# A change to a kernel

A Trainium2 kernel in raw Bass. Each change is traced through the code before it is run; then its result is given, and at the end why.

## The inputs

From the reference program:

~~~python
kernel_name = 'mk_prb_d2_jaxref_r8_d4d57d'
~~~

The reference program's inputs, by name, type and shape:

~~~text
L0_attn_X: float32 [8, 256, 128]
L0_attn_ln_g: float32 [128]
L0_attn_ln_b: float32 [128]
L0_attn_W_up1: float32 [256, 128]
L0_attn_conv_w: float32 [256, 1, 4]
L0_attn_conv_b: float32 [256]
L0_attn_W_ll: float32 [288, 256]
L0_attn_b_ll: float32 [288]
L0_attn_A_log: float32 [256, 16]
L0_attn_W_up2: float32 [256, 128]
L0_attn_W_down: float32 [128, 256]
L0_attn_b_down: float32 [128]
L0_ffn_Wr: float32 [128, 8]
L0_ffn_W1: float32 [8, 128, 512]
L0_ffn_b1: float32 [8, 512]
L0_ffn_W2: float32 [8, 512, 128]
L0_ffn_b2: float32 [8, 128]
L1_attn_Wq: float32 [8, 16, 16]
L1_attn_Wk: float32 [8, 16, 16]
L1_attn_Wv: float32 [8, 16, 16]
L1_attn_W1: float32 [128, 128]
L1_attn_W2: float32 [128, 128]
L1_attn_gn_w: float32 [128]
L1_attn_gn_b: float32 [128]
L1_ffn_Wr: float32 [128, 16]
L1_ffn_br: float32 [16]
L1_ffn_W1: float32 [16, 128, 512]
L1_ffn_b1: float32 [16, 512]
L1_ffn_W2: float32 [16, 512, 128]
L1_ffn_b2: float32 [16, 128]
~~~

## The kernel

This version passes the check below. Parts that the changes do not touch are left out, as marked.

~~~python
from contextlib import ExitStack
import concourse.bass as bass
from concourse import mybir
F32 = mybir.dt.float32
BF16 = mybir.dt.bfloat16
I32 = mybir.dt.int32
U32 = mybir.dt.uint32
ALU = mybir.AluOpType
ACT = mybir.ActivationFunctionType
AX = mybir.AxisListType
P = 128
NB, L = 8, 256
T = NB * L
# ... lines 14 to 16 left out
DI, N, K = 256, 16, 4
NH2 = DI // P
LP = L + K
HID = 512
HC = HID // P
E0, KTOP = 8, (T * 2) // 8
E1 = 16
# ... lines 24 to 30 left out
EPS = 1e-5
ROW1 = P + 2
# ... lines 33 to 38 stand in the diff
    def __call__(self, ins):
        ins.then_inc(self.sem, 1)
# ... lines 41 to 47 left out
    def loop(self, i, per):
        self.start, self.per, self.calls = self.n, per, 0
        self.n = self.start + i * per
# ... lines 51 to 53 left out
def layer_pair(nc, x, cf, mask_d, bits_i, bits_f, cols, conv_t, w_up1, w_up2, w_ll, a_log, a_log_t, w_down,
               wr0, w1_0, w2_0, b2_0, wq, wk, wv, wg, wo, wr1, br1, w1_1, w2_1, b_1, out):
    ctx = ExitStack()
    with ctx:
        def sb(name, shape, dt=F32):
            return ctx.enter_context(nc.sbuf_tensor(name, shape, dt))
        def sem(name):
            return ctx.enter_context(nc.semaphore(name))
        bank = [ctx.enter_context(nc.psum_tensor(f"bank{i}", [P, 512], F32)) for i in range(8)]
        acc = sb("acc", [P, NT, P])
        xnw = sb("xnw", [P, NT, ROW1])
# ... lines 65 to 68 left out
        w1b = sb("w1b", [P, 2, HID])
        w2b = sb("w2b", [P, 2, HC, P])
        xm = sb("xm", [P, NH2, T])
        gate = sb("gate", [P, NH2, T])
        delta = sb("delta", [P, NH2, T])
# ... lines 74 to 85 stand in the diff
        cb = sb("cb", [N, 2, L])
# ... lines 87 to 93 stand in the diff
        cfs = sb("cfs", [P, 129 + 128 + 128 + 128 + 1])
# ... lines 95 to 101 stand in the diff
        ltri = sb("ltri", [P, P], BF16)
        selb = sb("selb", [P, N, P], BF16)
        NCOL = cols.shape[1]
        colv = sb("colv", [P, NCOL])
        nega = sb("nega", [P, NH2, N])
        inva = sb("inva", [P, NH2, N])
# ... lines 108 to 112 left out
        wll = sb("wll", [P, NH2, DI + 2 * N])
        wdn = sb("wdn", [P, NH2, P])
        wr0s = sb("wr0s", [P, E0])
        bn = sb("bn", [P, NT, 12])
# ... lines 117 to 123 stand in the diff
        eqb = early[:, 1280:1280 + P // 2].bitcast(BF16).rearrange("p (t e) -> p t e", e=E0)
        cmpb = cmp3[:, 0, :, :]
# ... lines 126 to 145 left out
        exps = [zf[:, 1024 + CH * c:1024 + CH * (c + 1)] for c in (0, 1)] + [hb[:, CH * c:CH * (c + 1)] for c in range(2, 6)]
        logs, rests = ([arena[:, o + CH * c:o + CH * (c + 1)] for c in range(6)] for o in (4096, 0))
        exps += [w1b[:, a, :] for a in range(2)]
# ... lines 149 to 155 stand in the diff
        hot = [f[:, o:o + NT * P // 2].bitcast(BF16).rearrange("p (t r) -> p t r", t=NT) for f, o in
               [(xnT, 0), (xnT, NT * P // 2), (xnT, 0)] + [(arena, NT * P // 2 * k) for k in range(1, E0 - 2)]]
        w1e = [w1b[:, e % 2, :] if e % 6 < 2 else bdf[:, 1024 * e - 2048:1024 * e - 1536] for e in range(E0)]
        w2e = [w2b[:, e % 2, :, :] if e % 6 < 2 else
               bdf[:, 1024 * e - 1536:1024 * e - 1024].rearrange("p (c d) -> p c d", c=HC) for e in range(E0)]
        staged = [xnT[:, :].rearrange("p (t d) -> p t d", t=NT), xn]
        ye = gate[:, 1, 0:1024].rearrange("p (a q d) -> p a q d", a=2, q=4)
        rows = nc.dram_tensor("token_rows", [T, ROW], F32, kind="Internal").ap()
        moe = [nc.dram_tensor(f"expert_rows{e}", [T, P], F32, kind="Internal").ap() for e in range(E0)]
# ... lines 165 to 170 left out
        wr1s = zs[:, 3 * P:3 * P + E1]
# ... lines 172 to 178 stand in the diff
        xs = xnT[:, 0:8 * ROW1].rearrange("p (k r) -> p k r", k=8)
        ys = w1f[:, 4 * P:8 * P].rearrange("p (k d) -> p k d", k=4)
        xsT = sb("xsT", [P, 2, P])
        w1s = xm[:, 0, 0:2 * HID].rearrange("p (a h) -> p a h", a=2)
        b1t = sb("b1t", [P, E1, HC])
        b1s = sb("b1s", [P, 2, HC])
# ... lines 185 to 191 stand in the diff
        inc8 = sb("inc8", [P, 1, E1], I32)
# ... lines 193 to 213 left out
        smb = xm[:, 0, 5 * L:6 * L].rearrange("p (a d) -> p a d", a=2)
        oT = xm[:, 1, :]
        retT = hbuf[:, 0, :, :].rearrange("p c t -> p (c t)")
        C_LNG, C_LNB, C_CB, C_BD, C_BB, C_BC, C_DN, C_B10, C_GW, C_GB, C_EPS, C_HEAD = 0, 1, 2, 4, 6, 7, 8, 9, 41, 42, 43, 44
# ... lines 218 to 229 stand in the diff
        block = ctx.enter_context(nc.Block())
        def expert_steps(stages):
            for s in range(AHEAD, E0 + 3):
                for lag, f in stages:
                    if 0 <= s - lag < E0:
# ... lines 235 to 240 stand in the diff
            def step(t, u):
                for lag, f in stages:
                    k = t - lag
                    if not isinstance(k, int) or 0 <= k < SLOTT:
# ... lines 245 to 254 left out
        def c_bank(n2):
# ... lines 256 to 261 stand in the diff
            link = Chain(dve, S["dve_link"])
            V = nc.vector
            def bc(ap, n):
                return ap[:, :, None].broadcast_to([P, NT, n])
            def norm_stats(source, nth, q):
                for t in range(4 * q, 4 * q + 4):
                    link.more(V.bn_stats(bn[:, t, 0:6], source[:, t, :]))
                dve.wait_ge(S["dve_link"], link.n)
                for t in range(4 * q, 4 * q + 4):
                    link.more(V.bn_aggr(bn[:, t, 6:8], bn[:, t, 0:6]))
                dve.wait_ge(S["dve_link"], link.n)
                link(V.tensor_scalar(bn[:, 4 * q:4 * q + 4, 8], bn[:, 4 * q:4 * q + 4, 7], EPS, None, ALU.add))
                dve_at[nth, q] = link.n
            def normalize(dst, source, nth, q):
# ... lines 276 to 280 left out
                dve.wait_ge(S["dve_link"], link.n)
# ... lines 282 to 290 left out
            for nth, q, part in ((0, 0, 0), (0, 1, 0), (0, 0, 1), (0, 2, 0), (0, 1, 1), (0, 3, 0), (0, 2, 1), (1, 0, 0),
                                 (0, 3, 1), (1, 1, 0), (1, 0, 1), (1, 2, 0), (1, 1, 1), (1, 3, 0), (1, 2, 1), (1, 3, 1)):
                dst, source = norms[nth]
# ... lines 294 to 356 left out
            dve.sem_inc(S["gates_ready"], 1)
# ... lines 358 to 386 left out
            def last_steps(k):
                for c in (6, 7):
# ... lines 389 to 393 left out
                    elif k == 2:
                        dve.wait_ge(S["sp_free"], c + 1)
                        link.more(V.tensor_tensor(part(c), part(c), rests[c], ALU.subtract))
                    else:
                        add_log(c)
# ... lines 399 to 416 stand in the diff
                dve.sem_inc(S["y_free"], 1)
                V.tensor_tensor(yg[:, par, :, :], yg[:, par, :, :], gate[:, :, bass.ds(b * L, L)], ALU.mult).then_inc(S["yg_ready"], 1)
            iota_ps = bank[7][:, P:2 * P]
            def one_hot(e):
                V.tensor_tensor(hot[e], (iota_ps if e > 2 else iota_p)[:, None, :].broadcast_to([P, NT, P]),
                                place[:, :, e:e + 1].broadcast_to([P, NT, P]), ALU.is_equal).then_inc(S["hot_ready"], 1)
            def indices(e):
                dve.wait_ge(S["cp_ready"], e + 1)
                pair = bank[7][:, 0:8].rearrange("p (q c) -> p q c", c=2)
                link(V.tensor_reduce(idxf, pair, AX.X, ALU.add))
                V.tensor_copy(idx[:, 4 * e:4 * e + 4], idxf).then_inc(S["id_ready"], 1)
            def main(b, par, last=False):
                for s in range(16):
# ... lines 430 to 434 left out
                    dve.wait_ge(S["dw_ready"], b * 16 + s + 1)
# ... lines 436 to 444 left out
                    if not later(b, 1) and s < 12:
                        dve.wait_ge(S["dve_link"], link.n)
                        if s < 4:
                            add_log(2 + s)
                        elif s >= 8:
                            last_steps(s - 8)
                        dve_at["steps"] = link.n
                    if s == 4 and later(b, 1):
# ... lines 453 to 459 stand in the diff
            main(7, 1, True)
            mult(7, 15)
            finish(7, 1)
            dve.sem_inc(S["dve_done"], 1)
# ... lines 464 to 468 left out
                V.tensor_tensor(t, t, bank[YM_BANK[q]][:, :], ALU.add).then_inc(S["dve_done"], 1)
# ... lines 470 to 476 stand in the diff
                link(V.tensor_tensor(y, bank[4 + e % 2][:, :].rearrange("p (q d) -> p q d", q=4),
                                     b2r[:, e, None, :].broadcast_to([P, 4, P]), ALU.add))
                V.tensor_tensor(y, y, xg[e][:, :, P + e:P + e + 1].broadcast_to([P, 4, P]), ALU.mult).then_inc(S["ye_ready"], 1)
            def row_sum(e):
# ... lines 481 to 483 left out
                dve.wait_ge(S["dve_link"], link.n)
                dve.sem_inc(S["row_sum"], 1)
# ... lines 486 to 490 left out
            dve.sem_inc(S["layer0"], 1)
# ... lines 492 to 638 left out
                V.tensor_copy(b1s[:, u % 2, :], b1t[:, bass.ds(e, 1), :].rearrange("p e c -> p (e c)")).then_inc(S["w1_sb"], 1)
# ... lines 640 to 652 left out
                V.tensor_scalar(ys[:, u % 4, :], bank[6 + u % 2][:, 0:P], xs[:, u, P + 1:P + 2], None, ALU.mult).then_inc(S["y_sb"], 1)
# ... lines 654 to 667 left out
            for j in range(4):
                dve.wait_ge(S["y_ps"], SLOTT + j + 1)
                link.more(V.tensor_tensor(acc[:, j:NT:4, :], acc[:, j:NT:4, :],
                                          bank[j][:, :].rearrange("p (c d) -> p c d", c=4), ALU.add))
            dve.wait_ge(S["dve_link"], link.n)
# ... lines 673 to 678 left out
        def _(sp):
# ... lines 680 to 682 left out
            sp.dma_start(ident[:, :], cf[:, 0:P]).then_inc(S["ld_i"], 16)
# ... lines 684 to 691 stand in the diff
                sp.dma_start(dst, src).then_inc(S["ld_w"], 16)
            for dst, src in ((nega[:, :, :], a_log.rearrange("(h p) n -> p h n", p=P)),
# ... lines 694 to 696 left out
                             (abar[:, 0:4, :, :].rearrange("p a b l -> p (a b l)"), cf[:, P + 514:])):
                sp.dma_start(dst, src).then_inc(S["ld_late"], 16)
            def weights(e):
                mid = 1 < e < 6
                if e > 5:
                    sp.wait_ge(S["u_ready"], (e - 5) * HC)
                sp.dma_start(w1e[e], w1_0[e, :, :]).then_inc(S["w_mid" if mid else f"w1_in{e % 2}"], 16)
                if e > 5:
                    sp.wait_ge(S["ye_ready"], e - 5)
                sp.dma_start(w2e[e].rearrange("p c d -> p (c d)"), w2_0[e, :, :]).then_inc(S["w_mid" if mid else f"w2_in{e % 2}"], 16)
            sp.wait_ge(S["norm_ready"], 4)
            sp.dma_start(rows.rearrange("(p t) r -> p t r", p=P)[:, :, 0:P], xn[:, :, :]).then_inc(S["rows_x"], 16)
            sp.wait_ge(S["pool_link"], 4)
            for e in range(E0):
# ... lines 711 to 717 stand in the diff
            sp.wait_ge(S["dw_ready"], 7 * 16)
            for e in range(2, 6):
# ... lines 720 to 726 stand in the diff
                sp.dma_start(dst, src).then_inc(S["ld_late"], 16)
# ... lines 728 to 730 left out
            def resident(q):
                e = slice(4 * q, 4 * q + 4)
                sp.dma_start(w1r[:, e, :], w1_1.rearrange("e p h -> p e h")[:, e, :]).then_inc(S["ld_w1"], 16)
                sp.dma_start(w2r[:, e, :, :].rearrange("p e c d -> p e (c d)"),
                             w2_1.rearrange("e p h -> p e h")[:, e, :]).then_inc(S["ld_w1"], 16)
            def rows_in(e):
# ... lines 737 to 739 left out
                src = moe[e].rearrange("(p t) d -> p t d", p=P)
                if e < E0 - 1:
                    sp.dma_start(staged[e % 2], src).then_inc(S[f"rows_in{e % 2}"], 16)
                else:
                    for q in range(4):
                        sp.dma_start(staged[e % 2][:, 4 * q:4 * q + 4, :], src[:, 4 * q:4 * q + 4, :]).then_inc(S[f"pair_in{q}"], 16)
# ... lines 746 to 779 left out
        def _(pe):
# ... lines 781 to 809 left out
            def count_ties(k):
# ... lines 811 to 813 left out
                else:
                    of, o = (eqb[:, :, :], bank[4][:, 0:P]) if k == 1 else (chb, bank[4][:, P:2 * P])
                    pe.matmul(o[:, 0:P], ltri[:, :], of, start=True, stop=False, skip_group_check=True)
                    for d in range(1, NT):
                        m = pe.matmul(o[:, d * E0:P], onesb[:, :], of[:, 0:NT - d, :], start=False, stop=(d == NT - 1),
                                      skip_group_check=True)
# ... lines 820 to 846 left out
            def down(b, par, last):
                pe.wait_ge(S["yg_ready"], b + 1)
                pe.wait_ge(S["pro_bte"], 8 if last else b + 3)
                for h in range(NH2):
                    m = pe.matmul(M0[:, 0:L], wdn[:, h, :], yg[:, par, h, :], start=(h == 0), stop=(h == NH2 - 1))
                m.then_inc(S["dn_ready"], 1)
            Y_BOTH = 4
            def y_sum(b, s):
                n2, h = s // 2, s % 2
                pe.wait_ge(S["q_ready"], b * 16 + s + 1)
                if s == 0:
                    pe.wait_ge(S["y_free"], b + 1)
                pe.matmul(Y[:, h * L:(h + 1) * L], ident[:, :], zb[:, s % 8, 0, :], start=(s == 0), stop=(s == 15),
                          skip_group_check=True).then_inc(S["p_free"], 1)
# ... lines 861 to 868 stand in the diff
                m.then_inc(S["p_free"], 1)
            def compact(e):
                pe.wait_ge(S["hot_ready"], e + 1)
                if e:
                    pe.wait_ge(S["id_ready"], e)
                else:
                    pe.wait_ge(S["m_evac"], 8)
                for t in range(NT):
                    m = pe.matmul(bank[7][:, 0:8], hot[e][:, t, :], tokp[:, t, e, :, :], start=(t == 0), stop=(t == NT - 1))
                m.then_inc(S["cp_ready"], 1)
            def c_rows(b, par, n2):
                if n2 > 1 or later(b, 1):
                    pe.wait_ge(S["p_ready"], b * 16 + 2 * n2)
                for r in range(2):
                    m = pe.matmul(c_bank(n2)[:, r * L:(r + 1) * L], selb[:, 2 * n2 + r, :], csp[:, par, :], start=True, stop=True)
                m.then_inc(S["cbc_ready"], 1)
            def main(b, par, more):
                first = isinstance(b, int) and b == 0
                for s in range(16):
# ... lines 888 to 901 stand in the diff
                        y_both(s - YLAG)
                    elif s >= YLAG:
                        y_sum(b, s - YLAG)
                    elif not first:
# ... lines 906 to 947 left out
            def steps(j):
# ... lines 949 to 1068 left out
            def scores(b, par):
# ... lines 1070 to 1074 left out
                for r in range(2):
                    for c in range(2):
                        for j in range(4):
                            rows = slice(32 * j, 32 * j + 32)
# ... lines 1079 to 1113 left out
            def hidden_bias():
                pe.wait_ge(S["dve_done"], 10)
                pe.wait_ge(S["ld_b"], 16)
                for c in range(HC):
                    m = pe.transpose(bank[5][:, c * E1:(c + 1) * E1], bias1[:, c * P:(c + 1) * P], ident[0:E1, 0:E1])
# ... lines 1119 to 1125 stand in the diff
                    m = pe.matmul(bank[5][rows, t // 4 * P:(t // 4 + 1) * P], sc[:, t, :], ident[:, :], start=True, stop=True)
                m.then_inc(S["turned_ps"], 1)
            def centred(q):
                pe.wait_ge(S["r_free"], 2 * q + 2)
                if q == 0:
                    pe.wait_ge(S["turned_sb"], 2)
# ... lines 1132 to 1224 left out
            for c in range(4):
                for j in range(4):
                    rows = slice(32 * j, 32 * j + E1)
# ... lines 1228 to 1231 left out
        def _(act):
# ... lines 1233 to 1264 left out
            act.wait_ge(S["dve_link"], dve_at["smax0"])
# ... lines 1266 to 1275 left out
            link(nc.scalar.activation(invat[:, :], invat[:, :], ACT.Copy, scale=-1.0))
            link(nc.scalar.activation(nega[:, :, :], nega[:, :, :], ACT.Copy, scale=-1.0))
            def pro_a(b, par):
                act.wait_ge(S["pro_x"], b + 1)
                if not (isinstance(b, int) and b < 2):
# ... lines 1281 to 1301 stand in the diff
            def pro_b3(b, par):
                act.wait_ge(S["csp_r2"], b + 1)
                nc.scalar.activation(csp[64:64 + N, par, :], cres[:, 1, :], ACT.Copy).then_inc(S["csp_lo"], 1)
            def pro_c(b, par):
                act.wait_ge(S["m_ready"], b + 1)
                if not (isinstance(b, int) and b < 2):
                    act.wait_ge(S["yg_ready"], b - 1)
# ... lines 1309 to 1321 stand in the diff
                act.sem_inc(S["act_past"], 1)
                nc.scalar.activation(ymt[:, bass.ds(b * L, L)], bank[6][:, 0:L], ACT.Identity,
                                     bias=colv[:, C_DN:C_DN + 1]).then_inc(S["dn_evac"], 1)
            def main(b, par, more):
                for s in range(16):
                    n2, h = s // 2, s % 2
                    act.wait_ge(S["ab_free"], b * 16 + s + 1)
                    act.sem_inc(S["act_past"], 1)
                    for r in range(2):
                        n = 2 * n2 + r
# ... lines 1332 to 1341 stand in the diff
                        down_a(b - 2, par)
                    if more:
                        if s == 5:
                            pro_a(b + 1, 1 - par)
                        if s == 10:
# ... lines 1347 to 1352 stand in the diff
                        if s == 1:
# ... lines 1354 to 1363 left out
            def size_parts(j):
                for h in range(NH2):
                    c = 2 * j + h
                    o = bank[(6 if j < NC - 1 else 0) + h][:, :]
                    act.wait_ge(S["sp_ps"], c + 1)
                    nc.scalar.activation(exps[c], o, ACT.Abs, bias=colv[:, C_BD + h:C_BD + h + 1]).then_inc(S["abs_r"], 1)
                    nc.scalar.activation(delta[:, h, j * CH:(j + 1) * CH], o, ACT.Relu, bias=colv[:, C_BD + h:C_BD + h + 1]
                                         ).then_inc(S["sp_free"], 1)
# ... lines 1372 to 1394 left out
            act.wait_ge(S["rest_ready"], 6)
            act.wait_ge(S["ln_r"], 6)
            act.wait_ge(S["act_link"], link.n)
            act.wait_ge(S["dve_link"], dve_at["delta"])
            main(0, 0, True)
            act.wait_ge(S["dve_link"], dve_at["steps"])
            main(1, 1, True)
            with act.Fori(0, 2) as i:
                main(i * 2 + 2, 0, True)
# ... lines 1404 to 1410 stand in the diff
                if e > 1:
                    act.wait_ge(S["d_ready"], e - 1)
                for c in range(HC):
                    act.wait_ge(S["u_ready"], e * HC + c + 1)
                    k = C_B10 + e * HC + c
                    nc.scalar.activation(hbuf[:, e % 2, c, :], bank[c][:, :], ACT.Gelu, bias=colv[:, k:k + 1]
                                         ).then_inc(S["h_ready"], 1)
            def rows_out(e):
                act.wait_ge(S["xg_ps"], e + 1)
                if e > 1:
                    act.wait_ge(S["u_ready"], (e - 1) * HC)
                nc.scalar.activation(xgT[:, e % 2, :], bank[6][:, :], ACT.Copy).then_inc(S["xg_sb"], 1)
# ... lines 1423 to 1533 left out
            def x_out(k, u):
                act.wait_ge(S["xT_ps"], k + 1)
                if later(k, 2):
                    act.wait_ge(S["up_hi"], k - 1)
                nc.scalar.activation(xsT[:, u % 2, :], bank[4 + u % 2][:, 0:P], ACT.Copy).then_inc(S["xT_sb"], 1)
            def relu_lo(k, u):
                act.wait_ge(S["up_lo"], k + 1)
                if later(k, 2):
                    act.wait_ge(S["y_ps"], k - 1)
                act.wait_ge(S["w1_sb"], k + 1)
# ... lines 1544 to 1546 left out
                m.then_inc(S["hT_lo"], 1)
            slot_steps(act, ((0, x_out), (1, relu_lo)))
        @block.gpsimd
        def _(pool):
            link = Chain(pool, S["pool_link"])
            for name, n in (("psd_free", 4), ("ab_free", 8), ("p_ready", 2), ("y_free", 1), ("p_free", 8), ("dn_evac", 1), ("dn_ready", 2),
                            ):
                pool.sem_inc(S[name], n)
            link(nc.gpsimd.memset(z2p[:, :, 0:K - 1], 0.0))
# ... lines 1556 to 1561 stand in the diff
            m.then_inc(S["wconv_ready"], 1)
            nc.gpsimd.dma_start(xd.rearrange("(p k) d -> p k d", p=P), blank[:, None, 0:ROW1].broadcast_to([P, SLOTT, ROW1])
                                ).then_inc(S["scattered"], 16)
            pool.wait_ge(S["ld_c"], 32)
            link(nc.gpsimd.tensor_tensor(parity[:, :], colv[:, C_HEAD:C_HEAD + 4], colv[:, C_HEAD + 4:C_HEAD + 8], ALU.add))
            nc.gpsimd.tensor_tensor(parity[:, 0:2], parity[:, 0:2], parity[:, 2:4], ALU.add).then_inc(S["parity_ready"], 1)
            pool.wait_ge(S["norm_ready"], 4)
            nc.gpsimd.tensor_tensor(acc[:, :, :], acc[:, :, :], xn[:, :, :], ALU.add).then_inc(S["sum_ready"], 1)
            def pro_x(b, par):
                if not (isinstance(b, int) and b < 2):
                    pool.wait_ge(S["pro_x"], b - 1)
                pool.sem_inc(S["pool_past"], 1)
                nc.gpsimd.tensor_copy(xcur[:, par, :, :], xm[:, :, bass.ds(b * L, L)]).then_inc(S["xcur_ready"], 1)
            def pro_c(b, par):
                pool.wait_ge(S["csp_hi"], b + 1)
                if not (isinstance(b, int) and b == 0):
                    pool.wait_ge(S["csp_lo"], b)
                nc.gpsimd.tensor_tensor(cres[:, 0, :], ccur[:, par, :], csp[0:N, par, :], ALU.subtract).then_inc(S["csp_r"], 1)
                if not (isinstance(b, int) and b == 0):
                    pool.wait_ge(S["m_ready"], b)
                nc.gpsimd.tensor_tensor(cb[:, par, :], ccur[:, par, :], bcur[:, par, :], ALU.mult).then_inc(S["cb_ready"], 1)
            def pro_m(b, par):
                pool.wait_ge(S["csp_mid"], b + 1)
                pool.sem_inc(S["pool_past"], 1)
                nc.gpsimd.tensor_copy(cmid[:, :], cres[:, 0, :]).then_inc(S["pool_link"], 1)
                pool.wait_ge(S["pool_link"], b + link.n + 1)
                nc.gpsimd.tensor_tensor(cres[:, 1, :], cres[:, 0, :], cmid[:, :], ALU.subtract).then_inc(S["csp_r2"], 1)
            def pro_bd(b, par, n2):
                if n2 == 0:
                    pool.wait_ge(S["pro_bte"], b + 1)
# ... lines 1592 to 1604 stand in the diff
                    in_offset=bass.IndirectOffsetOnAxis(ap=idx[:, 4 * e + q:4 * e + q + 1], axis=0)
                    ).then_inc(S[f"xg_in{e}"], 16)
# ... lines 1607 to 1619 stand in the diff
                    if more:
                        if s == 3:
                            pro_c(b + 1, 1 - par)
                        if s == 5:
# ... lines 1624 to 1635 stand in the diff
                pool.wait_ge(S["exp_r"], c + 1)
                link(nc.gpsimd.tensor_scalar(rests[c], exps[c], 1.0, -1.0, ALU.add, ALU.add))
                link(nc.gpsimd.tensor_tensor(rests[c], rests[c], exps[c], ALU.subtract))
                pool.wait_ge(S["sp_free"], c + 1)
                nc.gpsimd.tensor_tensor(part, part, rests[c], ALU.subtract).then_inc(S["rest_ready"], 1)
            pool.wait_ge(S["psd_free"], 4 + 2)
            pro_x(0, 0)
            pro_x(1, 1)
            for c in range(6):
                less_rest(c)
# ... lines 1646 to 1651 stand in the diff
            for n2 in range(2, 5):
                pro_bd(0, 0, n2)
# ... lines 1654 to 1677 left out
            for b in range(NB):
                pool.wait_ge(S["kv_sb"], b + 1)
                m = nc.gpsimd.tensor_tensor(ktok[:, b, :].rearrange("p (h d) -> p h d", h=HEADS),
                                            ktok[:, b, :].rearrange("p (h d) -> p h d", h=HEADS),
                                            maskd[:, :, P - 1:P].broadcast_to([P, HEADS, HD]), ALU.mult)
            m.then_inc(S["kd_ready"], 1)
# ... lines 1684 to 1690 stand in the diff
            retained_by = {8: 1, 14: 2, 18: 3, 20: 4, 24: 5, 27: 6, 30: 7, 31: 8}
            for w in range(2):
                pool.wait_ge(S["scattered"], (1 + w * NT) * 16)
# ... lines 1694 to 1696 left out
                for t in range(NT):
# ... lines 1698 to 1702 left out
                    nc.gpsimd.indirect_dma_start(
                        out=xd, out_offset=bass.IndirectOffsetOnAxis(ap=slot[:, w, t:t + 1], axis=0),
                        in_=xnw[:, t, :], in_offset=None).then_inc(S["scattered"], 16)
            def rows_out(k, u):
                pool.wait_ge(S["y_sb"], k + 1)
                pool.sem_inc(S["pool_past"], 1)
# ... lines 1709 to 1713 left out
def kernel(**inputs):
# ... lines 1715 to 1721 left out
    bid = np.zeros((P, P + 1), f)
    bid[r, r] = 1
# ... lines 1724 to 1727 left out
    cf = np.concatenate([ident, bid, np.ones((P, P), f), np.triu(np.ones((P, P), f), 1),
# ... lines 1729 to 1759 left out
    arrays = dict(
        x=a["L0_attn_X"].reshape(T, P), cf=cf, mask_d=mask, bits_i=rounds((1, 2, 3)).astype(np.int32), bits_f=rounds((1, 3, 1)).astype(f),
        cols=col, conv_t=a["L0_attn_conv_w"].reshape(DI, K).T,
# ... lines 1763 to 1776 left out
~~~

## The check

Each version is built for the chip and then run in the instruction-level simulator with its race detector on. The run must end, and the outputs must be finite and agree with the reference within bounds. A version can fail by a data race, a semaphore race, a deadlock, NaN or inf, wrong values, a read of memory that it has not written, or a refusal by the build. The simulator fills memory that was never written with NaN and refuses most reads of bytes that still belong to an earlier tile.

## Change 1, to the kernel above

~~~diff
--- before.py
+++ after.py
@@ -33,6 +33,8 @@
 ROW = P + E0
 PB = HID + P
 ROUNDS = 16
+HALF = P // 2
+BAND = HALF + 1
 class Chain:
     def __init__(self, eng, sem):
         self.eng, self.sem, self.n, self.calls = eng, sem, 0, 0
@@ -74,12 +76,14 @@
         zbuf = sb("zbuf", [P, 4, 2, L])
         arena = sb("arena", [P, E1 * HID])
         abar = arena[:, 0:4096].rearrange("p (a b l) -> p a b l", a=8, b=2)
-        bd = sb("bd", [P, 2, 2, N, P + 1])
+        bdm = sb("bd", [P, 8256])
+        bdf = bdm[:, :]
+        bd = [bdf[:, o:o + 2 * N * BAND].rearrange("p (c n t) -> p c n t", c=2, n=N) for o in (0, 4128)]
+        xT = [bdf[:, o:o + 4 * DI].rearrange("p (c a d) -> p c a d", c=2, a=2) for o in (2 * N * BAND, 7168)]
         zb = arena[:, 4096:8192].rearrange("p (a b l) -> p a b l", a=8, b=2)
         hb = hbuf[:, :, :, :].rearrange("p a c t -> p (a c t)")
         xnf = xnw[:, :, :].rearrange("p t d -> p (t d)")
         xcur = hb[:, 0:1024].rearrange("p (a h l) -> p a h l", a=2, h=NH2)
-        xT = xnf[:, 0:1024].rearrange("p (a c d) -> p a c d", a=2, c=2)
         bcur = sb("bcur", [N, 2, L])
         ccur = sb("ccur", [N, 2, L])
         cres = sb("cres", [N, 2, L])
@@ -87,7 +91,8 @@
         cmid = sb("cmid", [N, L], BF16)
         csp = sb("csp", [P, 2, L], BF16)
         btok = sb("btok", [P, 2, 2, N])
-        crow = hb[:, 2048:4096].rearrange("p (k h l) -> p k h l", k=4, h=NH2)
+        crow = [f[:, o:o + 2 * L].rearrange("p (h l) -> p h l", h=NH2) for f, o in
+                [(hb, 2048 + 2 * L * k) for k in range(4)] + [(xnf, 0), (xnf, 2 * L)]]
         mcur = hb[:, 1024:2048].rearrange("p (a h l) -> p a h l", a=2, h=NH2)
         yg = xnf[:, 1024:2048].rearrange("p (a h l) -> p a h l", a=2, h=NH2)
         ident = sb("ident", [P, P])
@@ -95,7 +100,7 @@
         iota_p = cfs[:, 385:513]
         iota_k = iota_p[:, 0:SLOTT]
         own_p = cfs[:, 513:514]
-        bid = cfs[:, 0:129]
+        band = cfs[:, 0:BAND]
         ones_f = cfs[:, 129:257]
         iota_e = iota_p[:, 0:E1]
         onesb = sb("onesb", [P, P], BF16)
@@ -117,7 +122,7 @@
         sc = sb("sc", [P, NT, E1])
         gts = sb("gts", [P, NT, E0])
         sm = sb("sm", [P, 4, NT])
-        early = bd[:, 1, :, :, :].rearrange("p c n t -> p (c n t)")
+        early = bdf[:, 4128:8256]
         bis = early[:, 0:3 * ROUNDS * E0].bitcast(I32).rearrange("p (r c e) -> p r c e", c=3, e=E0)
         bfs = early[:, 512:512 + 3 * ROUNDS * E0].rearrange("p (r c e) -> p r c e", c=3, e=E0)
         cmp3 = early[:, 1024:1024 + 3 * P // 2].bitcast(BF16).rearrange("p (c t e) -> p c t e", c=3, e=E0)
@@ -149,7 +154,6 @@
         rests += [w2b[:, a, :, :].rearrange("p c d -> p (c d)") for a in range(2)]
         logs += [xnf[:, 1024 + CH * a:1024 + CH * (a + 1)] for a in range(2)]
         xmf = xm[:, :, :].rearrange("p h t -> p (h t)")
-        bdf = bd[:, :, :, :, :].rearrange("p a c n t -> p (a c n t)")
         xg = [f.rearrange("p (q r) -> p q r", q=4) for f in
               [xmf[:, o:o + 4 * ROW] for o in (0, 4 * ROW)] + [bdf[:, 4128 + 4 * ROW * k:4128 + 4 * ROW * (k + 1)] for k in range(E0 - 2)]]
         xgT = xmf[:, 4096 - 1024:4096].rearrange("p (a s) -> p a s", a=2)
@@ -172,7 +176,7 @@
         wkvr = zs[:, P:3 * P + E1]
         wvr = zs[:, 2 * P:3 * P + E1]
         br1s = zs[:, 6 * P:6 * P + E1]
-        w1r = bd[:, :, :, :, :].rearrange("p a c n t -> p (a c n t)")[:, 0:E1 * HID].rearrange("p (e h) -> p e h", e=E1)
+        w1r = bdf[:, 0:E1 * HID].rearrange("p (e h) -> p e h", e=E1)
         w2r = arena[:, :].rearrange("p (e c d) -> p e c d", e=E1, c=HC)
         w1f = w1b[:, :, :].rearrange("p a h -> p (a h)")
         w2f = w2b[:, :, :, :].rearrange("p a c d -> p (a c d)")
@@ -185,7 +189,7 @@
         rstd = sb("rstd", [P, NT, HEADS])
         yw = [xn, zs[:, 0:NT * P].rearrange("p (t d) -> p t d", t=NT)]
         hT = hbuf[:, 1, :, :].rearrange("p (a b) t -> p a (b t)", a=2)[:, :, 0:HID]
-        blank = bd[:, 0, 0, :, :].rearrange("p n t -> p (n t)")
+        blank = bdf[:, 0:ROW1]
         bias1 = w2f[0:E1, 0:HID]
         gT = w2f[:, 0:CH]
         b2q = w2f[:, CH:CH + P]
@@ -218,12 +222,12 @@
         names = ("act_past dve_past pe_past pool_past "
                  "rows_at0 rows_at1 rows_at2 rows_at3 ld_i ld_r ld_s sum_ready norm_ready norm_root shift_ready norm2_ready ld_c ld_w ld_late pe_done dve_done wconv_ready act_link dve_link pool_link "
                  "ps_ready ps_free psd_ready psd_free ab_ready ab_free dw_ready cbc_ready crow_ready z_ready p_ready q_ready p_free "
-                 "y_free xcur_ready rest_ready sp_ps sp_free pro_x pro_xe pro_bt pro_bte bd_ready csp_hi csp_r csp_mid csp_r2 csp_lo "
+                 "y_free xcur_ready rest_ready sp_ps sp_free pro_x pro_xe pro_bt pro_bte bd_ready bda_ready csp_hi csp_r csp_mid csp_r2 csp_lo "
                  "cb_ready m_ready m_evac yg_ready dn_ready dn_evac "
-                 "u_ready h_ready d_ready w1_in0 w1_in1 w2_in0 w2_in1 w_mid b2_in layer0 rows_x gates_ready rows_g moe_zero hot_ready cp_ready id_ready "
+                 "u_ready h_ready d_ready w1_in0 w1_in1 w2_in0 w2_in1 w_mid band_b2_in layer0 rows_x gates_ready moe_zero hot_ready cp_ready id_ready "
                  "xg_in0 xg_in1 xg_in2 xg_in3 xg_in4 xg_in5 xg_in6 xg_in7 xg_ps xg_sb ye_ready added0 added1 rows_in0 rows_in1 row_sum "
                  "ee abs_r exp_r sm_exp ln_r cnt_in cnt_out "
-                 "ld_w1 ld_b ld_bp wsel_ready scattered rows_at4 rows_at5 rows_at6 rows_at7 xT_ps xT_sb up_lo up_hi hT_lo hT_hi w1_sb turned_ps turned_sb y_ps y_sb "
+                 "ld_w1 ld_b ld_bp scattered rows_at4 rows_at5 rows_at6 rows_at7 xT_ps xT_sb up_lo up_hi hT_lo hT_hi w1_sb turned_ps turned_sb y_ps y_sb "
                  "y_row0 y_row1 y_row2 y_row3 pair_in0 pair_in1 pair_in2 pair_in3 all_sum sum_out "
                  "kv_ps kv_sb vs_sb parity_ready kd_ready st_ps st_sb qk_ps qk_sb qd_sb s_ready pm_ready r_ps r_free vm_zero gc_ready gsq_ready gv_ready groot rstd_ready rstd_x rstd_t rstd_sb o_ready gate_ps gate_sb gated").split()
         S = {n: sem(n) for n in names}
@@ -235,6 +239,8 @@
                         f(s - lag)
         C_BANK, R_BANK = (5, 4, 0, 1), (3, 6, 7, 2)
         YM_BANK = (2, 3, 4, 5)
+        POOL_ROWS = (1, 2, 3, 5, 6, 7)
+        NZ = len(POOL_ROWS)
         Z2_BANK = (4, 5, 6, 1)
         KV_BANK = (4, 5, 6, 7, 0, 1, 2, 3)
         def slot_steps(eng, stages):
@@ -256,6 +262,8 @@
             return bank[3 + n2 % 2]
         def later(k, n):
             return not isinstance(k, int) or k >= n
+        def rows_by(n2):
+            return sum(1 for m in POOL_ROWS if m <= n2)
         dve_at = {}
         @block.vector
         def _(dve):
@@ -399,18 +407,15 @@
             def mult(b, s):
                 n2, h = s // 2, s % 2
                 dve.wait_ge(S["cbc_ready"], b * 8 + n2 + 1)
-                dve.wait_ge(S["crow_ready"], b * 4 + (n2 + 1) // 2) if n2 or later(b, 1) else None
+                dve.wait_ge(S["crow_ready"], b * NZ + rows_by(n2)) if n2 or later(b, 1) else None
                 dve.wait_ge(S["ab_free"], b * 16 + (s + 9))
-                for r in range(1 if n2 % 2 else 2):
+                for r in range(1 if n2 in POOL_ROWS else 2):
                     n = 2 * n2 + r
                     m = V.scalar_tensor_tensor(out=zb[:, s % 8, r, :], in0=zb[:, s % 8, r, :], scalar=inva[:, h, n:n + 1],
                                                in1=c_bank(n2)[:, r * L:(r + 1) * L], op0=ALU.mult, op1=ALU.mult)
                 m.then_inc(S["p_ready"], 1)
             def finish(b, par):
-                dve.wait_ge(S["m_evac"], b + 1)
-                if later(b, 2):
-                    dve.wait_ge(S["dn_ready"], b + 1)
-                link(V.tensor_tensor(yg[:, par, :, :], xm[:, :, bass.ds(b * L, L)], mcur[:, par, :, :], ALU.mult))
+                dve.wait_ge(S["sum_ready"], b + 2)
                 dve.wait_ge(S["p_free"], b * 16 + (16 + 8))
                 yf = yg[:, par, :, :].rearrange("p h l -> p (h l)")
                 link(V.tensor_tensor(yf, bank[5][:, :], yf, ALU.subtract))
@@ -453,7 +458,7 @@
                         finish(b - 1, 1 - par)
             main(0, 0)
             with dve.Fori(0, 3) as i:
-                link.loop(i, 4)
+                link.loop(i, 2)
                 main(i * 2 + 1, 1)
                 main(i * 2 + 2, 0)
             link.end(3)
@@ -470,7 +475,7 @@
             def gated(e):
                 dve.wait_ge(S["d_ready"], e + 1)
                 if e == 0:
-                    dve.wait_ge(S["b2_in"], 16)
+                    dve.wait_ge(S["band_b2_in"], 48)
                 if e > 1:
                     dve.wait_ge(S[f"added{e % 2}"], 64 * (e // 2))
                 y = ye[:, e % 2, :, :]
@@ -684,8 +689,11 @@
             sp.dma_start(wr0s[:, :], wr0).then_inc(S["ld_r"], 16)
             for dst, src in ((bis[:, :, :, :], bits_i), (bfs[:, :, :, :], bits_f)):
                 sp.dma_start(dst, src).then_inc(S["ld_s"], 16)
-            for dst, src in ((colv[:, :], cols), (cfs[:, :], cf[:, P:P + 514])):
+            for dst, src in ((colv[:, :], cols), (cfs[:, 129:514], cf[:, P + 129:P + 514])):
                 sp.dma_start(dst, src).then_inc(S["ld_c"], 16)
+            for a in range(2):
+                rows_of = slice(a * HALF, (a + 1) * HALF)
+                sp.dma_start(cfs[rows_of, 0:BAND], cf[rows_of, P + a * HALF:P + a * HALF + BAND]).then_inc(S["band_b2_in"], 16)
             for k in range(K):
                 sp.dma_start(convb[:, k, :], conv_t[k, :].partition_broadcast(P)).then_inc(S["ld_w"], 16)
             for dst, src in ((wup1, w_up1), (wup2, w_up2)):
@@ -711,7 +719,8 @@
                 sp.dma_start(moe[e].rearrange("(p k) d -> p k d", p=P), blank[:, None, 0:P].broadcast_to([P, NT, P])
                              ).then_inc(S["moe_zero"], 16)
             sp.wait_ge(S["gates_ready"], 1)
-            sp.dma_start(rows.rearrange("(p t) r -> p t r", p=P)[:, :, P:ROW], gts[:, :, :]).then_inc(S["rows_g"], 16)
+            sp.wait_ge(S["rows_x"], 16)
+            sp.dma_start(rows.rearrange("(p t) r -> p t r", p=P)[:, :, P:ROW], gts[:, :, :]).then_inc(S["rows_x"], 16)
             sp.wait_ge(S["dve_link"], dve_at["steps"])
             for e in range(2):
                 weights(e)
@@ -720,7 +729,7 @@
                 weights(e)
             sp.wait_ge(S["dve_done"], 7)
             sp.dma_start(b2r, b2_0.rearrange("e d -> (e d)").partition_broadcast(P).rearrange("p (e d) -> p e d", e=E0)
-                         ).then_inc(S["b2_in"], 16)
+                         ).then_inc(S["band_b2_in"], 16)
             for dst, src in ((maskd, mask_d[:, 0:HEADS * SC].rearrange("p (h c) -> p h c", h=HEADS)[:, :, 0:P]),
                              (latef[:, HEADS * P:(HEADS + 2) * P], mask_d[:, HEADS * SC:HEADS * SC + 2 * P]), (wqs, wq), (wks, wk), (wvs, wv), (wgs, wg), (wos, wo),
                              (wr1s, wr1), (br1s, br1[0, :].partition_broadcast(P))):
@@ -861,8 +870,8 @@
             def y_both(s):
                 n2, h = s // 2, s % 2
                 pe.wait_ge(S["p_ready"], 7 * 16 + s + 3)
-                if n2 % 2:
-                    pe.wait_ge(S["z_ready"], 7 * 8 + 2 * (s // 4) + s % 2 + 1)
+                if n2 in POOL_ROWS:
+                    pe.wait_ge(S["z_ready"], 7 * 2 * NZ + 2 * POOL_ROWS.index(n2) + s % 2 + 1)
                 for r in range(2):
                     m = pe.matmul(Y[:, h * L:(h + 1) * L], ident[:, :], zb[:, s % 8, r, :], start=False, stop=(s == 15 and r == 1),
                                   skip_group_check=True)
@@ -888,14 +897,20 @@
                     n2, h = s // 2, s % 2
                     if s == 1:
                         pe.wait_ge(S["csp_lo"], b + 1)
-                    if h == 0:
-                        pe.wait_ge(S["bd_ready"], b * 8 + n2 + 1)
+                    if h == 0 and first:
+                        pe.wait_ge(S["bd_ready"], n2 + 1)
+                    elif h == 0 and n2 % 2:
+                        pe.wait_ge(S["bda_ready"], b * 4 + n2 // 2 - 3)
+                    elif h == 0:
+                        pe.wait_ge(S["bd_ready"], b * 4 + n2 // 2 + 5)
                     pe.wait_ge(S["ab_free"], b * 16 + s + (7 if s < 2 and par == 0 else 6))
                     o = dw_bank(par, s)[:, :].rearrange("p (n t) -> p n t", n=2)
-                    pe.matmul(o[:, :, 0:P + 1], xT[:, par, 0, h * P:(h + 1) * P], bd[:, par, 0, 2 * n2:2 * n2 + 2, :],
-                              start=True, stop=False, skip_group_check=True)
-                    pe.matmul(o[:, :, P:L], xT[:, par, 1, h * P:(h + 1) * P], bd[:, par, 1, 2 * n2:2 * n2 + 2, 0:P],
-                              start=False, stop=True, skip_group_check=True).then_inc(S["dw_ready"], 1)
+                    for q in range(4):
+                        w = BAND if q < 3 else HALF
+                        m = pe.matmul(o[:, :, q * HALF:q * HALF + w], xT[par][:, q // 2, q % 2, h * P:(h + 1) * P],
+                                      bd[par][:, q // 2, 2 * n2:2 * n2 + 2, 0:w], start=(q == 0), stop=(q == 3),
+                                      skip_group_check=True)
+                    m.then_inc(S["dw_ready"], 1)
                     if h == 1:
                         c_rows(b, par, n2)
                     if not more and s - YLAG >= Y_BOTH:
@@ -1119,7 +1134,7 @@
                 m.then_inc(S["turned_ps"], 1)
             def selected():
                 pe.wait_ge(S["dve_done"], 10)
-                pe.wait_ge(S["wsel_ready"], 1)
+                pe.wait_ge(S["kd_ready"], 2)
                 pe.wait_ge(S["turned_sb"], 1)
                 for t in range(NT):
                     rows = slice(32 * (t % 4), 32 * (t % 4) + E1)
@@ -1281,21 +1296,31 @@
                     act.wait_ge(S["dw_ready"], b * 16 - 16)
                     act.wait_ge(S["cb_ready"], b - 1)
                     act.wait_ge(S["cbc_ready"], b * 8 - 8)
-                nc.scalar.activation(xT[:, par, :, :].rearrange("p c d -> p (c d)"), bank[6][:, :], ACT.Copy).then_inc(S["ee"], 1)
+                for a in range(2):
+                    rows_of = slice(a * HALF, (a + 1) * HALF)
+                    nc.scalar.activation(xT[par][rows_of, :, a, :], bank[6][rows_of, :].rearrange("p (c d) -> p c d", c=2), ACT.Copy
+                                         ).then_inc(S["ee"], 1)
                 nc.scalar.activation(bcur[:, par, :], bank[7][0:N, 0:L], ACT.Identity, bias=colv[0:N, C_BB:C_BB + 1]
                                      ).then_inc(S["ee"], 1)
                 nc.scalar.activation(ccur[:, par, :], bank[7][0:N, L:2 * L], ACT.Identity, bias=colv[0:N, C_BC:C_BC + 1]
                                      ).then_inc(S["ee"], 1)
-                act.wait_ge(S["ee"], b * 3 + 3)
+                act.wait_ge(S["ee"], b * 4 + 4)
                 nc.scalar.activation(csp[0:N, par, :], ccur[:, par, :], ACT.Copy).then_inc(S["pro_xe"], 1)
                 act.wait_ge(S["pro_xe"], b + 1)
                 act.sem_inc(S["csp_hi"], 1)
             def pro_b(b, par):
                 act.wait_ge(S["pro_bt"], b + 1)
                 if not (isinstance(b, int) and b < 2):
-                    act.wait_ge(S["bd_ready"], b * 8 - 8)
+                    act.wait_ge(S["bd_ready"], b * 4)
                 nc.scalar.activation(btok[:, par, :, :].rearrange("p c n -> p (c n)"), bank[6][:, 0:2 * N], ACT.Copy
                                      ).then_inc(S["pro_bte"], 1)
+            def pro_bd(b, par, n2):
+                if n2 == 1:
+                    act.wait_ge(S["pro_bte"], b + 1)
+                for c in range(2):
+                    for n in (2 * n2, 2 * n2 + 1):
+                        m = nc.scalar.activation(bd[par][:, c, n, :], band, ACT.Copy, scale=btok[:, par, c, n:n + 1])
+                m.then_inc(S["bda_ready"], 1)
             def pro_b2(b, par):
                 act.wait_ge(S["csp_r"], b + 1)
                 nc.scalar.activation(csp[32:32 + N, par, :], cres[:, 0, :], ACT.Copy).then_inc(S["csp_mid"], 1)
@@ -1309,13 +1334,14 @@
                 nc.scalar.activation(mcur[:, par, :, :].rearrange("p h l -> p (h l)"), bank[7][:, :], ACT.Copy
                                      ).then_inc(S["m_evac"], 1)
             ymt = z2p[:, :, :].rearrange("p b l -> p (b l)")
-            def scaled_row(b, k):
-                act.wait_ge(S["cbc_ready"], b * 8 + 2 * k + 2)
+            def scaled_row(b, n2):
+                n = 2 * n2 + 1
+                act.wait_ge(S["cbc_ready"], b * 8 + n2 + 1)
                 if later(b, 1):
-                    act.wait_ge(S["q_ready"], b * 16 + 4 * k - 12)
+                    act.wait_ge(S["q_ready"], b * 16 + 2 * n2 - 14)
                 for h in range(NH2):
-                    m = nc.scalar.activation(crow[:, k, h, :], c_bank(2 * k + 1)[:, L:2 * L], ACT.Copy,
-                                             scale=inva[:, h, 4 * k + 3:4 * k + 4])
+                    m = nc.scalar.activation(crow[POOL_ROWS.index(n2)][:, h, :], c_bank(n2)[:, L:2 * L], ACT.Copy,
+                                             scale=inva[:, h, n:n + 1])
                 m.then_inc(S["crow_ready"], 1)
             def down_a(b, par):
                 act.wait_ge(S["dn_ready"], b + 3)
@@ -1332,10 +1358,12 @@
                         m = nc.scalar.activation(abar[:, s % 8, r, :], delta[:, h, bass.ds(b * L, L)], ACT.Exp,
                                                  scale=negs[:, h, n:n + 1])
                     m.then_inc(S["ab_ready"], 1)
-                    if s in (5, 9, 13):
-                        scaled_row(b, (s - 5) // 4)
+                    if s % 2 and (s - 3) // 2 in POOL_ROWS:
+                        scaled_row(b, (s - 3) // 2)
                     if s == 1 and not (isinstance(b, int) and b == 0):
-                        scaled_row(b - 1, 3)
+                        scaled_row(b - 1, 7)
+                    if s == 2 and not (isinstance(b, int) and b == 0):
+                        pro_bd(b, par, 7)
                     if s == 0 and not (isinstance(b, int) and b == 0):
                         pro_c(b, par)
                     if s == 2 and not (isinstance(b, int) and b < 2):
@@ -1347,6 +1375,8 @@
                             pro_b(b + 1, 1 - par)
                             pro_b2(b + 1, 1 - par)
                             pro_b3(b + 1, 1 - par)
+                        if s in (11, 13, 15):
+                            pro_bd(b + 1, 1 - par, s - 10)
                     if not later(b, 1):
                         if s == 0:
                             size_parts(NC - 1)
@@ -1404,7 +1434,7 @@
                 main(i * 2 + 3, 1, True)
             main(6, 0, True)
             main(7, 1, False)
-            scaled_row(7, 3)
+            scaled_row(7, 7)
             down_a(6, 0)
             down_a(7, 1)
             def gelus(e):
@@ -1556,6 +1586,9 @@
             link(nc.gpsimd.memset(csp[:, :, :], 0.0))
             link(nc.gpsimd.memset(blank[:, 0:ROW1], 0.0))
             link(nc.gpsimd.memset(blank[:, P:P + 1].bitcast(I32), 2 * T))
+            for par in range(2):
+                for a in range(2):
+                    link(nc.gpsimd.memset(xT[par][a * HALF:(a + 1) * HALF, :, 1 - a, :], 0.0))
             pool.wait_ge(S["ld_w"], 6 * 16)
             for k in range(K):
                 m = nc.gpsimd.tensor_tensor(wconv[:, k, :], wup1, convb[:, k, :], ALU.mult)
@@ -1592,13 +1625,17 @@
                     if not (isinstance(b, int) and b < 2):
                         pool.wait_ge(S["dw_ready"], b * 16 - 16)
                 n = slice(2 * n2, 2 * n2 + 2)
-                for c in range(2):
-                    m = nc.gpsimd.tensor_tensor(bd[:, par, c, n, :], bid[:, None, :].broadcast_to([P, 2, P + 1]),
-                                                btok[:, par, c, n, None].broadcast_to([P, 2, P + 1]), ALU.mult)
-                m.then_inc(S["bd_ready"], 1)
+                nc.gpsimd.tensor_tensor(bd[par][:, :, n, :], band[:, None, None, :].broadcast_to([P, 2, 2, BAND]),
+                                        btok[:, par, :, n, None].broadcast_to([P, 2, 2, BAND]), ALU.mult
+                                        ).then_inc(S["bd_ready"], 1)
+            def state_part(b, par):
+                pool.wait_ge(S["m_evac"], b + 1)
+                pool.wait_ge(S["dn_ready"], b + 1)
+                nc.gpsimd.tensor_tensor(yg[:, par, :, :], xm[:, :, bass.ds(b * L, L)], mcur[:, par, :, :], ALU.mult
+                                        ).then_inc(S["sum_ready"], 1)
             def gather(e, q):
                 if q == 0:
-                    pool.wait_ge(S["rows_g"], 16)
+                    pool.wait_ge(S["rows_x"], 32)
                     pool.wait_ge(S["id_ready"], e + 1)
                 nc.gpsimd.indirect_dma_start(
                     out=xg[e][:, q, :], out_offset=None, in_=rows,
@@ -1607,13 +1644,15 @@
             def main(b, par, more):
                 for s in range(16):
                     both = not more and s >= 4
-                    if s // 2 % 2 or not both:
+                    mine = s // 2 in POOL_ROWS
+                    if mine or not both:
                         pool.wait_ge(S["p_ready"], b * 16 + s + 3)
-                    if s // 2 % 2:
-                        nc.gpsimd.tensor_tensor(zb[:, s % 8, 1, :], zb[:, s % 8, 1, :], crow[:, s // 4, s % 2, :], ALU.mult
+                    if mine:
+                        k = POOL_ROWS.index(s // 2)
+                        nc.gpsimd.tensor_tensor(zb[:, s % 8, 1, :], zb[:, s % 8, 1, :], crow[k][:, s % 2, :], ALU.mult
                                                 ).then_inc(S["z_ready"], 1)
                         if not both:
-                            pool.wait_ge(S["z_ready"], b * 8 + 2 * (s // 4) + s % 2 + 1)
+                            pool.wait_ge(S["z_ready"], b * 2 * NZ + 2 * k + s % 2 + 1)
                     if not both:
                         nc.gpsimd.tensor_tensor(zb[:, s % 8, 0, :], zb[:, s % 8, 0, :], zb[:, s % 8, 1, :], ALU.add
                                                 ).then_inc(S["q_ready"], 1)
@@ -1624,12 +1663,14 @@
                             pro_m(b + 1, 1 - par)
                         if s == 8 and not (isinstance(b, int) and b == 6):
                             pro_x(b + 2, par)
-                        if s >= 7 and s % 2:
-                            pro_bd(b + 1, 1 - par, (s - 7) // 2)
+                        if s in (7, 9, 11, 13):
+                            pro_bd(b + 1, 1 - par, s - 7)
                     elif s in (5, 7, 8, 9, 11, 12, 13, 15):
                         k = (5, 7, 8, 9, 11, 12, 13, 15).index(s)
                         gather(k // 4, k % 4)
-                    if s in (1, 3, 5):
+                    if s == 10:
+                        state_part(b, par)
+                    if not later(b, 1) and s in (1, 3, 5):
                         pro_bd(b, par, 5 + s // 2)
             def less_rest(c):
                 part = delta[:, c % 2, c // 2 * CH:(c // 2 + 1) * CH]
@@ -1646,6 +1687,7 @@
             pro_c(0, 0)
             pool.wait_ge(S["scattered"], 16)
             pool.wait_ge(S["moe_zero"], 16 * E0)
+            pool.wait_ge(S["band_b2_in"], 32)
             for n2 in range(2):
                 pro_bd(0, 0, n2)
             pro_m(0, 0)
@@ -1684,7 +1726,7 @@
             pool.wait_ge(S["dve_done"], 9)
             link.n = link.n + NB
             link(nc.gpsimd.tensor_tensor(sc[:, :, :], sc[:, :, :], mkb[:, :, :], ALU.mult))
-            pool.sem_inc(S["wsel_ready"], 1)
+            pool.sem_inc(S["kd_ready"], 1)
             pool.wait_ge(S["dve_done"], 10)
             pool.wait_ge(S["scattered"], 16)
             scores_by = {6: 8, 11: 9, 12: 12, 16: 16, 19: 20, 22: 24, 26: 28, 28: 31}
~~~

### Trace

1. Hunks in order, no judgement.
 - HALF = 64 and BAND = 65 are added.
 - `bdm` is [P, 8256]. bd[0] is 0..2080, xT[0] 2080..3104, bd[1] 4128..6208, xT[1] 7168..8192.
 - `crow` becomes six tiles: four in hb 2048..4096, two in xnf 0..512 and 512..1024.
 - `bid` becomes `band`; `early`, `bdf`, `w1r` and `blank` are re-expressed.
 - Semaphores: bda_ready and band_b2_in come in; b2_in, rows_g and wsel_ready go.
 - DVE: crow_ready counts by NZ = 6; the first multiply leaves `finish`, which now waits sum_ready; loop links go 4 to 2.
 - SP: band loads, rows_x reused.
 - PE: four matmuls per step, new waits.
 - ACT: split xT copy, `pro_bd`, more scaled rows.
 - Pool: zeroing of xT halves, one-instruction `pro_bd`, `state_part`, six z rows, kd_ready reused.

2. Does the half-band product give the old result? Rows 64a+i of `band` hold `cf[rows_of, P + 64a : P + 64a + 65]`, which is a slice of `bid`, so band[64a+i, t] is 1 at t = i and -1 at t = i+1. For q = 2c+a, xT[par][:, c, a, :] is zero outside half a. Columns q*64..q*64+64 therefore receive x*btok, from the second on less that of the token before, and the 65th column receives minus that of the half's last row. q = 0 starts the bank; later matmuls overwrite clear bits or add to that 65th column, which matches the Trainium skill's PSUM page on `has_written`. Width ends at 192+64 = 256. The arithmetic holds.

3. Are the xT zeros written before PE reads, and kept? Pool memsets run before `pro_bd(0, 0, 0)`, whose bd_ready PE awaits. ACT writes only the complementary partitions. Seen `early` views end at 4128+1344 = 5472, below 7168; any further views lie in lines left out. `weights(2..5)` fill 0..4096 after dw_ready 112, the end of batch 6. No visible clash.

4. Band counting: two loads give 32, awaited by Pool; b2 makes 48, issued after dve_done 7. cfs 65..129 is unwritten and no printed line reads it. ACT first reads `band` at s = 11 of batch 0, after ab_free progress that needed PE's dw and hence Pool's wait. rows_x: SP waits for 16 before the second DMA, and gather waits 32. These are ordered.

5. bd counts. Batch 0: Pool does n2 = 0..7, giving bd_ready 8, and PE waits n2+1. Batch 1: Pool at s = 7, 9, 11, 13 does n2 = 0, 2, 4, 6, so n2 = 0 needs 9, and 1*4+0+5 = 9. ACT does 1, 3, 5 at s = 11, 13, 15 and 7 at s = 2 of the next main; n2 = 1 needs 1 and 4+0-3 = 1. Batch 7, n2 = 7: 28+3-3 = 28, the total of seven batches. btok reuse waits bd_ready b*4, equal to 8+4(b-2). ACT overwrites odd bd rows only after `pro_a` waited dw_ready b*16-16. The counts close, and ee at 4 per batch matches four increments.

6. crow: `(s - 3) // 2` at s = 5, 7, 9, 13, 15 gives 1, 2, 3, 5, 6, and s = 1 gives row 7. Reuse waits q_ready b*16+2*n2-14, which is Pool's second half-step of that n2 in batch b-1. c_bank is refilled only after p_ready for n2-2, and DVE's mult there waited crow_ready, so ACT and DVE reads of one bank are serial. z_ready uses 12 per batch, consistently.

7. `state_part` counts: sum_ready is 1 from acc, then b+2 after batch b, the value `finish` awaits. dn_ready starts at 2, so b+1 means down(b-2) is done, which frees yg[par] from its earlier yg use. `link.loop(i, 2)` fits one link in each of two finishes.

8. yg has another tenant. Is it gone when `state_part(0, 0)` writes? `yg = xnf[:, 1024:2048]`, so yg[:, 0] is xnf 1024..1536 and yg[:, 1] 1536..2048. `logs += [xnf[:, 1024 + CH * a:...] for a in range(2)]` makes logs[6] and logs[7] the same bytes, CH being 512 as in the other aliases. DVE handles chunks 6 and 7 in `last_steps(s - 8)` for s = 8..11 of main(0, 0). k = 2 subtracts rests, and the final branch, `add_log(c)`, is k = 3, at s = 11; it is the consumer of logs[6].

9. Before the change the write was DVE's own, in `finish(0)` at s == 4 of main(1), after s = 11 in the same queue. Now it is Pool's, at s = 10 of its batch-0 main. What has Pool waited for? p_ready 0+10+3 = 13; with 2 preset this means mult(0, 0)..mult(0, 10). The tail `main(7, 1, True)` then `mult(7, 15)` points to a lag of one, so mult(0, 10) issues in DVE step 11. The lines after `if not later(b, 1) and s < 12:` hold only the s == 4 finish, so the mult sits above that block and its increment can arrive before `add_log(6)` in step 11 has read logs[6].

10. Do the other waits cover it? `pool.wait_ge(S["dn_ready"], b + 1)` asks for 1 and the preset is 2. `m_evac` 1 comes from ACT's pro_c(0), at a place in lines left out. ACT's main(0, 0) waits on DVE directly only through ab_free s+1, which even at s = 15 asks for 8 freed steps, short of step 11. The explicit `act.wait_ge(S["dve_link"], dve_at["steps"])` follows ACT's main(0, 0). SP and ACT wait on dve_at["steps"]; the printed Pool lines show no such wait before s = 10. Thus Pool's write to xnf 1024..1536 and DVE's read of logs[6] have no printed order. Engines run independently, as the Trainium skill's architecture page says.

11. Remaining places. kd_ready reaches 2 after the sc multiply, and `selected` awaits 2. For crow[4] and crow[5] in xnf 0..1024, ACT already wrote there as xT in pro_a(0), so the waits for xn readers lie in lines left out. state_part(7) reads xm 1792..2048 while gathers fill xm flat 0..1088: disjoint. Pool's operand [P, 2, 2, 65] has three free dims, fitting three-dimensional patterns.

12. Weighing: the band arithmetic and counters hold. The exposed place is `state_part(0, 0)` writing yg over logs[6] while DVE's step 11 may still read it. It depends on the unseen place of mult within a step and on pro_c(0), so it is likely rather than certain. Forecast: a data race on those xnf bytes.

Verdict before the run: it fails with a data race (chance of passing: 36 in 100).

### Result

The version failed with a data race.

~~~text
RaceCondition: Single-core race (core 0)
WRITE(xnw) without proper synchronization with prior op READ(xnw) which is DVE instruction #271, but this WRITE is only synchronized with DVE instructions through #270.
Prior Instruction I-590 : DVE TensorTensor wait:S[ln_r]>=7 out=[dt.float32@delta_set+1536:[[4096, 128], [1, 512]]] in=[dt.float32@delta_set+1536:[[4096, 128], [1, 512]], dt.float32@xnw_set+1024:[[2080, 128], [1, 512]]] op=AluOpType.add  update:S[dve_link]++1
Current Instruction I-7335 :  PL TensorTensor wait:S[dn_ready]>=1 out=[dt.float32@xnw_set+1024:[[2080, 128], [1, 512]]] in=[dt.float32@xm_set:[[4096, 128], [2048, 2], [1, 256]], dt.float32@hbuf_set+1024:[[4096, 128], [1, 512]]] op=AluOpType.mult  update:S[sum_ready]++1
~~~

## Trying a fix

Step 10 found this fault: the Pool multiply I-7335 writes `yg[:, 0]` at xnw+1024 while DVE's `add_log(6)`, I-590, still reads `logs[6]`. Its printed waits reach #270, not #271. Pool needs the count `dve_at["steps"]`, which covers `logs[7]` and `state_part(1, 1)` too.

~~~diff
--- before.py
+++ after.py
@@ -1630,4 +1630,6 @@
                                         ).then_inc(S["bd_ready"], 1)
             def state_part(b, par):
+                if not later(b, 1):
+                    pool.wait_ge(S["dve_link"], dve_at["steps"])
                 pool.wait_ge(S["m_evac"], b + 1)
                 pool.wait_ge(S["dn_ready"], b + 1)
~~~

The last `dve_at["steps"]` is recorded after step 11 of `main(0, 0)`, so both log chunks have been read. No cycle is expected: Pool's next wait, `p_ready` 14, already needs `mult(0, 11)`, likely in DVE step 12. The next increment of `dve_link` comes in `finish(0)`, behind `sum_ready` 2, hence after this wait. The remaining risk is a second fault hidden so far, such as the ACT writes to `bd[1]` or `crow[4]`. Chance of passing: 74 in 100.

The patched version passed the check.

The run confirms that the wait orders the write behind the read; it was not run on a chip. The patch cures the fault and gives up the overlap of the batch 0 product with DVE's step 11. "Pool's next wait, `p_ready` 14" is false: `m_evac` 1 and `dn_ready` 1 come first. That the next `dve_link` increment is in `finish(0)` guesses at left-out lines. The write to `yg[:, 0]` needs only the count after `add_log(6)`; the recorded count also waits for `add_log(7)`.

## Why change 1 failed

The Trainium skill's architecture page says that engines run in parallel and synchronize only through semaphores. On DVE the product in `finish` came behind the read and behind waits that covered it, and the change took that away without a wait in its place. A chip could therefore put the state product into `delta`, if Pool's write lands after `logs[6]` is filled and before DVE has read it (not run).

The trace in hindsight. Steps 8 to 10 decided it. Step 9's one-step lag was inferred around left-out lines; the message's #270 against #271 fits it. Step 10's doubt over `pro_c(0)` is settled: `m_evac` brought no order in this run.

Step 11 is false in "ACT already wrote there as xT in pro_a(0)" for all of `xnf` 0..1024. `pro_a(0)` with par 0 wrote only 0..512 in the old layout; 512..1024 is par 1, written by the call `pro_a(b + 1, 1 - par)` at s == 5 of batch 0. Its left-out doubt about the two `crow` tiles there raises nothing in the run of the patched version, which keeps them.

To carry over. When an instruction moves to another engine, list every aliased view of the bytes it reads and writes. Check that waits now order each conflicting access, a read or a write, that came before or after it in the old engine's queue.
